# A change to a kernel

A Trainium2 kernel in raw Bass. Each change is traced through the code before it is run; then its result is given, and at the end why.

## The inputs

From the reference program:

~~~python
kernel_name = 'mk_gnn_resnorm_d2_gnn_r16_c739b2'
~~~

The reference program's inputs, by name, type and shape:

~~~text
x: float32 [6250, 256]
src: int32 [100000]
dst: int32 [100000]
edge_attr_64: float32 [100000, 64]
L0_gnn_W1: float32 [320, 256]
L0_gnn_b1: float32 [256]
L0_gnn_W2: float32 [256, 256]
L0_gnn_b2: float32 [256]
L0_gnn_Wg: float32 [320, 256]
L0_gnn_bg: float32 [256]
L0_gnn_gamma: float32 [256]
L0_gnn_beta: float32 [256]
L1_gnn_W: float32 [256, 256]
L1_gnn_b: float32 [256]
~~~

## The kernel

This version passes the check below. Parts that the changes do not touch are left out, as marked.

~~~python
import math
from contextlib import ExitStack
import numpy as np
import concourse.bass as bass
import concourse.mybir as mybir
P = 128
GROUP = 512
TILES = 4
STEP = 2 * TILES
HOP_SLOTS = 4
HOT_TURNS = 4
HOP_STEP = HOP_SLOTS * TILES
# ... lines 13 to 43 left out
def wait_count(engine, semaphore, count):
    if not isinstance(count, int) or count > 0:
        engine.wait_ge(semaphore, count)
class Dense:
    def __init__(self, nodes, edges, blocks):
# ... lines 49 to 53 left out
        self.runs = [(n, end, many, width) for (n, many, width), (end, *_) in zip(RUNS, RUNS[1:] + ((self.tiles,),))]
        self.units = [(n, many, width) for first, end, many, width in self.runs for n in range(first, end, many)]
        self.shared = sum(n < CARRY_FROM for n, _, _ in self.units)
        self.first, self.last, self.start, self.tile_start = [], [], [0], [0]
        for k in range(SEGMENTS):
            self.first.append(0 if k == 0 else min(u for u, (n, many, _) in enumerate(self.units)
                                                   if self.upper[n + many] >= self.span * k))
            self.last.append(max(u for u, (n, _, _) in enumerate(self.units) if self.lower[n] < self.span * (k + 1)))
# ... lines 62 to 67 left out
    def tiles_of_segment(self, k):
        n, many, _ = self.units[self.last[k]]
# ... lines 70 to 75 left out
    def tile_entries_of(self, e):
        k, (n, many, _) = self.segment(e), self.unit(e)
# ... lines 78 to 82 left out
    def pieces(self, k):
        tiles = self.tiles_of_segment(k)
        e = self.start[k]
        for first, end, many, _ in self.runs:
            first, end = max(first, tiles[0]), min(end, tiles[-1] + 1)
            if first < end:
                yield e, e + (end - first) // many, slice(first, end, many)
# ... lines 90 to 96 left out
    def touches(self, e):
        n, _, width = self.unit(e)
# ... lines 99 to 102 left out
    def banks_of(self, e):
        wide = self.unit(e)[2] * self.per_block > 512
        return [2 * (e % 2), 2 * (e % 2) + 1] if wide else [e % 4]
    def last_in_banks(self, e):
        return max([f for f in range(max(0, e - 6), e) if set(self.banks_of(f)) & set(self.banks_of(e))], default=-1)
    def tensor_cost(self, e):
        _, many, width = self.unit(e)
# ... lines 110 to 112 left out
    def turns(self, groups):
# ... lines 114 to 116 left out
        for _ in range(groups):
# ... lines 118 to 133 left out
def gnn_kernel(nc, x, src, dst, edge_attr, W1, b1, W2, b2, Wg, bg, gamma, beta, Wl, bl, out):
    N, H = x.shape
    E, DE = edge_attr.shape
    KC = H // P
    H2 = 2 * H
    NG = -(-E // GROUP)
# ... lines 140 to 142 left out
    OVERLAP = NG * GROUP - E
# ... lines 144 to 148 left out
    assert KC * P == H and 2 * DE == P and NG % HOP_SLOTS == 0 and R <= P and OVERLAP < GROUP
# ... lines 150 to 156 left out
    entry_of = [e for e in range(NE) for _ in tile_entries[e]]
    DR = DENSE // 2
    SPARSE = NG - DENSE
    WIDEST = max(width for _, _, width in RUNS)
    PITCH = plan.span + WIDEST
    assert DENSE % 2 == 0 and (RUN + 1) * P < 2048 and plan.first[0] == 0 and SHARED < plan.first[1]
    assert all((end - first) % many == 0 for first, end, many, _ in plan.runs)
    assert all(w * NB <= 512 or w % 2 == 0 and w * NB <= 1024 for _, _, w in RUNS)
# ... lines 165 to 168 left out
    w_l_saved = nc.dram_tensor("w_l_saved", (P, KC * H), F32, kind="Internal").ap()
    counts_saved = nc.dram_tensor("counts_saved", (NM - BLOCKS, P, NB, P), F16, kind="Internal").ap()
    with ExitStack() as ctx:
# ... lines 172 to 175 left out
        banks = ctx.enter_context(nc.psum_tensor("banks", [P, 8, 512], F32))
# ... lines 177 to 179 left out
        def at(name, offset, shape, dt=F32):
            return nc.alloc_sbuf_tensor_at(name, shape, dt, offset=arena_at + offset).ap()
        x3_room = at("x3_room", 0, [P, NB * H])
        EDGE_AT = 50176
        w_e_hi = at("w_e_hi", EDGE_AT, [P, H2], F32R)
        w_e_lo = at("w_e_lo", EDGE_AT + 2048, [P, H2], F32R)
        w_2_hi = at("w_2_hi", EDGE_AT + 4096, [P, KC, H], F32R)
        w_2_lo = at("w_2_lo", EDGE_AT + 6144, [P, KC, H], F32R)
        bias_in = at("bias_in", EDGE_AT + 8192, [P, H2])
        bias_core = at("bias_core", 111232, [P, H])
        ea = at("ea", EDGE_AT + 12288, [P, 2, TILES, DE])
        ea_turned_sb = at("ea_turned_sb", EDGE_AT + 14336, [P, 2, GROUP], F32R)
        gate = [at("gate0", EDGE_AT + 18432, [P, TILES, H]), at("gate1", 107136, [P, TILES, H])]
        x_turned_sb = at("x_turned_sb", EDGE_AT + 22528, [P, 2, KC, P])
        HIDDEN_HI_AT = ((75264, 77312), (EDGE_AT + 22528, EDGE_AT + 8192))
        HIDDEN_LO_AT = ((79360, 81408), (EDGE_AT + 10240, 99968))
        hidden_hi, hidden_lo = ([[at(f"{name}{s}{k}", places[s][k], [P, GROUP], F32R) for k in range(KC)] for s in range(2)]
                                for name, places in (("hidden_hi", HIDDEN_HI_AT), ("hidden_lo", HIDDEN_LO_AT)))
# ... lines 198 to 204 stand in the diff
        def scratch(name, k, dt=F32):
            return at(name, 75264 + k * ROW if k < 3 else 99904 + (k - 3) * ROW, [P, ND], dt)
        src_i, low_i, high_i = (scratch(n, k, I32) for k, n in enumerate(("src_i", "low_i", "high_i")))
        dst_c, high_c, min_c, span_c, dense_a = (scratch(n, k + 3) for k, n in enumerate(
            ("dst_c", "high_c", "min_c", "span_c", "dense_a")))
        dense_b, dense_v, dense_n = (scratch(n, k) for k, n in enumerate(("dense_b", "dense_v", "dense_n")))
        assert 75264 + 3 * ROW <= 83456 and 91712 + 4 * NB * WIDEST <= 99904
        parts = at("parts", 0, [P, NB, H2], F16)
        counts = at("counts", EDGE_AT, [P, NB, PITCH], F16)
# ... lines 214 to 217 left out
        h_turned_sb = at("h_turned_sb", LAST_AT + 14336, [P, 2, KC, P])
        w_l_turned = at("w_l_turned", LAST_CODES, [P, KC, H])
# ... lines 220 to 224 left out
        (last_scale, last_mean, last_less, last_shift, less_top, sums, lse) = (
            at(n, 115072 + 224 * k, [P, NB]) for k, n in enumerate(
                ("last_scale", "last_mean", "last_less", "last_shift", "less_top", "sums", "lse")))
        NODE_AT, CODES_AT, CODE_ROOM = 102016, 102784, 1824
        assert 91712 + STEP * HP * 4 <= 99968 and NODE_AT + 608 + 8 * CHUNK <= CODES_AT and KC == 2
        assert EDGE_AT + NB * PITCH * 2 <= NODE_AT and LAST_AT + 16384 <= CODES_AT + 1568
        codes_at = [CODES_AT + CODE_ROOM * n for n in range(CODES)]
        codes = [at(f"codes{n}", where, [P, NB * WIDEST], F16) for n, where in enumerate(codes_at)]
        low_hot = [at(f"low_hot{n}", where + 1568, [P, P], F16) for n, where in enumerate(codes_at)]
# ... lines 234 to 249 left out
        ident = sb("ident", [P, P])
        ones = sb("ones", [P, P])
        iota = sb("iota", [P, P])
        wide = sb("wide", [P, NB * WIDEST], F16)
# ... lines 254 to 257 left out
        pair = 2 * GROUP
# ... lines 259 to 293 left out
        gathered = sb("gathered", [P, 2, TILES, H2])
        start_room = gathered[:, :, :, :].rearrange("p s j n -> p (s j n)")
        w_e = start_room[:, 0:H2]
        w_l = start_room[:, H2:H2 + KC * H].rearrange("p (k n) -> p k n", k=KC)
        w_2 = start_room[:, 2 * H2:3 * H2].rearrange("p (k n) -> p k n", k=KC)
        w_l_store = start_room[:, 3 * H2:3 * H2 + KC * H]
# ... lines 300 to 302 left out
        stats = at("stats", NODE_AT, [P, 2, CHUNK, 6])
        moments = at("moments", NODE_AT + 352, [P, 2, CHUNK, 2])
        squares = at("squares", NODE_AT + 480, [P, 2, CHUNK])
        guess = at("guess", NODE_AT + 544, [P, 2, CHUNK])
        term = at("term", NODE_AT + 608, [P, 2, CHUNK])
        deviation = at("deviation", 106880, [P, 2, 2, CHUNK])
        shift = at("shift", 106880 + 128, [P, 2, CHUNK])
        w_x = room[:, 0:KC * H2].rearrange("p (k n) -> p k n", k=KC)
        msg = room[:, 0:STEP * H].rearrange("p (u n) -> p u n", u=STEP)
        names = """rows_loaded wx_loaded setup_loaded consts_ready iota_made agg_cleared rows_made tables_turned
# ... lines 313 to 319 stand in the diff
        slow_begun part_free
        codes_ready column_cleared built strip_ready evac_done column_added
        far_signed far_free far_ready far_spread far_hot far_gathered far_copied
        h_turned h_ready logits_done logit_rows logit_top expd y_added y_stats y_moments lse_ready
        y_deviation y_shift y_ready_act y_ready_dve""".split()
        S = {n: sem(n) for n in names}
        for c in range(NC):
            S[f"x_loaded{c}"] = sem(f"x_loaded{c}")
            S[f"x3_moved{c}"] = sem(f"x3_moved{c}")
            S[f"scaled{c}"] = sem(f"scaled{c}")
        for k in range(2):
            for n in ("hot_ready scattered agg_added slow_hot slow_scattered slow_added multiplied dense_half "
                      "dense_added part_upper part_ready").split():
                S[f"h{k}_{n}"] = sem(f"h{k}_{n}")
            for n in ("p_gathered", "ea_loaded", "hop_stored", "y_stored"):
# ... lines 335 to 348 left out
                step(g // 2, g % 2)
            with engine.Fori(1, R - 3) as i:
                for s in range(2):
                    step(i, s)
            for g in range(NG - 6, last):
                step(g // 2, g % 2)
        def msg_of(table, s, half):
            return table[:, TILES * s + 2 * half:TILES * s + 2 * half + 2, 0:H]
        def at_group(stage, i, s, lag):
# ... lines 358 to 363 stand in the diff
            rows = table[:, w:w + 1, 0:columns] if isinstance(w, int) else table[:, ds(w, 1), 0:columns]
            return rows.rearrange("p a n -> p (a n)")
        HOP_PAIRS = (2 * PAIRED - DENSE) // 2
        assert 0 < 2 * HOP_PAIRS <= SPARSE
        def add_of(turn):
            return turn // 2 if turn < 2 * HOP_PAIRS else turn - HOP_PAIRS
        def opens_bank(turn):
            return turn == 0 or add_of(turn) != add_of(turn - 1)
        def closes_bank(turn):
# ... lines 373 to 383 left out
        def chunk_pieces(c):
            first = CHUNK * c
            whole = CHUNK - (c == NC - 1)
            pieces = [(slice(P * first, P * (first + whole)), slice(0, P), slice(first, first + whole))]
            if whole < CHUNK:
                pieces.append((slice(P * (NB - 1), N), slice(0, TAIL), slice(NB - 1, NB)))
            return pieces
        def whole_rows(c):
            return slice(P * CHUNK * c, P * CHUNK * (c + 1))
        def chunk_copies(c):
            return len(chunk_pieces(c))
        complete = [2 * math.ceil((math.ceil(E * math.sqrt(P * CHUNK * (c + 1) / N) / GROUP) + MARGIN) / 2)
# ... lines 396 to 430 left out
        def dense_until(c):
            return max([i + 1 for i, m in enumerate(late_blocks) if m // CHUNK == c], default=0)
# ... lines 433 to 456 left out
        def at_chunk(stage, half, lag, first=0):
# ... lines 458 to 496 left out
        def _(sp):
            def load_rows(to, of):
                sp.dma_start(to, of).then_inc(S["rows_loaded"], 16)
            def load_x(c):
                for rows, parts_of, tiles in chunk_pieces(c):
                    sp.dma_start(agg[parts_of, tiles, 0:H], by_block(x, rows)).then_inc(S[f"x_loaded{c}"], 16)
            pairs = 2 * GROUP
            main, full = EDGE_ROWS * pairs, (R - 1) * pairs
            for rows, index in ((dst_rows, dst), (src_rows, src)):
                load_rows(rows[0:EDGE_ROWS, :, :], index[0:main].rearrange("(r s e) -> r s e", s=2, e=GROUP))
                load_rows(rows[EDGE_ROWS:R - 1, :, :], index[main:full].rearrange("(r s e) -> r s e", s=2, e=GROUP))
                load_rows(rows[R - 1:R, 0, :], index[full:full + GROUP].rearrange("(r e) -> r e", r=1))
                load_rows(rows[R - 1:R, 1, :], index[E - GROUP:E].rearrange("(r e) -> r e", r=1))
            for c in range(NC - 1):
                load_x(c)
            sp.wait_ge(S["agg_cleared"], 1)
            load_x(NC - 1)
            sp.wait_ge(S["w_copied"], 1)
            sp.dma_start(w_l_saved, w_l_store).then_inc(S["w_l_stored"], 16)
            sp.wait_ge(S["fits_known"], 1)
            sp.wait_ge(S["agg_cleared"], 2)
            for c in range(NC):
                for rows, parts_of, tiles in chunk_pieces(c):
# ... lines 520 to 526 stand in the diff
                else:
                    rows = edge_attr[ds(GROUP * g, GROUP), :]
                sp.dma_start(ea[:, s, :, :], rows.rearrange("(p j) d -> p j d", j=TILES)).then_inc(
                    S[f"ea_loaded{s}"], 16)
            def store_parts(k, c):
                sp.wait_ge(S[f"h{k}_part_ready"], parts_until(k, c))
                for rows, parts_of, tiles in chunk_pieces(c):
                    sp.dma_start(by_block(hop_table[k], rows), parts[parts_of, tiles, :]).then_inc(S[f"hop_stored{k}"], 16)
            def keep_x3(c):
                sp.wait_ge(S["node_rows"], rows_until(c))
                if c == NC - 1:
                    sp.wait_ge(S["node_work"], NODE_END - OWN_ROWS)
                sp.dma_start(by_block(x3_saved, whole_rows(c)), x3[:, CHUNK * c:CHUNK * (c + 1), :]).then_inc(
                    S[f"x3_moved{c}"], 16)
            def load_edges(first, last):
                with sp.Fori(first, last) as i:
                    for s in range(2):
                        load_ea(i, s)
            in_order = sp.value_load(fits[0:1, 0:1], min_val=0, max_val=1)
            with sp.If(in_order):
# ... lines 547 to 565 left out
            with sp.Else():
# ... lines 567 to 575 left out
            for m in range(KEPT_BLOCKS):
                j = m % BLOCKS
                sp.wait_ge(S["evac_done"], plan.complete(m) + 1)
                sp.wait_ge(S["column_added"], added(plan.complete(m) + 1))
                sp.dma_start(counts_saved[m], counts[:, 0:NB, P * j:P * (j + 1)]).then_inc(S[f"counts_kept{j}"], 16)
            for c in in_turn:
                store_parts(1, c)
            def load_x3(q):
                c = LAST[q]
                sp.wait_ge(S[f"x3_moved{c}"], 16 * (chunk_copies(c) + KEPT))
                if q < NC - 1:
                    wait_count(sp, S[f"y_stored{q % 2}"], 16 * (q // 2))
                else:
                    sp.wait_ge(S["h1_multiplied"], NM)
                sp.dma_start(last_rows(q), by_block(x3_saved, whole_rows(c))).then_inc(S[f"x3_moved{c}"], 16)
            sp.wait_ge(S["h0_multiplied"], NM)
            sp.wait_ge(S["w_l_stored"], 16)
            sp.dma_start(w_l_turned.rearrange("p k n -> p (k n)"), w_l_saved).then_inc(S["final_loaded"], 16)
            sp.dma_start(bias_l, bl.partition_broadcast(P)).then_inc(S["final_loaded"], 16)
            for kept in range(BLOCKS):
                sp.wait_ge(S[f"counts_kept{kept}"], 16 * (KEPT_BLOCKS // BLOCKS))
            loaded = 0
            for i in range(KEPT_BLOCKS):
                if i == 0:
                    sp.wait_ge(S["part_free"], NC)
                elif i < RING:
                    sp.wait_ge(S["h1_multiplied"], BLOCKS)
                else:
# ... lines 604 to 606 left out
                    sp.wait_ge(S["h1_multiplied"], BLOCKS + i - RING + 1)
                wait_count(sp, S[f"counts_back{i % RING}"], 16 * (i // RING))
                sp.dma_start(ring[:, i % RING, :, :], counts_saved[late_blocks[BLOCKS + i]]).then_inc(
# ... lines 610 to 614 left out
            for j in range(RING):
                sp.wait_ge(S[f"counts_back{j}"], 16 * len(range(j, KEPT_BLOCKS, RING)))
            for q in range(loaded, NC):
                load_x3(q)
            for s in range(2):
                sp.wait_ge(S[f"y_stored{s}"], 16 * sum(chunk_copies(LAST[q]) for q in range(s, NC, 2)))
        @block.gpsimd
        def _(pool):
            nc.gpsimd.memset(agg[:, NB - 1, :], 0.0).then_inc(S["agg_cleared"], 1)
            nc.gpsimd.memset(ident[:, :], 0.0).then_inc(S["iota_made"], 1)
            nc.gpsimd.iota(iota_i, pattern=[[1, P]], base=0, channel_multiplier=0).then_inc(S["iota_made"], 1)
            nc.gpsimd.iota(block_i, pattern=[[-P, NB]], base=0, channel_multiplier=0).then_inc(S["iota_made"], 1)
            nc.gpsimd.iota(place_i[:, :], pattern=[[1, 1]], base=0, channel_multiplier=1).then_inc(S["iota_made"], 1)
            nc.gpsimd.iota(wide_i, pattern=[[1, NB * WIDEST]], base=0, channel_multiplier=0).then_inc(
                S["iota_made"], 1)
            pool.wait_ge(S["iota_made"], 5)
            nc.gpsimd.affine_select(out=ident[:, :], in_=ident[:, :], compare_op=ALU.not_equal, fill=1.0, base=0,
# ... lines 632 to 638 left out
            if OVERLAP:
                for table in (1, 2):
                    rows = index_rows[0:R, table, 1, :]
                    nc.gpsimd.affine_select(
                        out=rows, in_=rows, compare_op=ALU.is_ge, fill=-1.0, base=(R - 1) * 2 * GROUP - OVERLAP,
                        pattern=[[1, GROUP]], channel_multiplier=-2 * GROUP).then_inc(S["pool_masked"], 1)
# ... lines 645 to 654 left out
            def add_beta(c):
# ... lines 656 to 658 left out
                nc.gpsimd.tensor_tensor(tiles, tiles, beta_all.unsqueeze(1).to_broadcast([P, CHUNK, H]),
# ... lines 660 to 666 left out
            def lower_msg(g):
                pool.wait_ge(S["msg_upper"], 2 * g + 1)
                nc.gpsimd.tensor_tensor(msg_of(msg_lo, g % 2, 0), msg_of(msg, g % 2, 0), msg_of(msg_hi, g % 2, 0).bitcast(F32),
                                        ALU.subtract).then_inc(S["msg_split0"], 1)
            for g in range(NG):
                if g >= 4:
                    lower_msg(g - 4)
                gather(p_table, gathered, 2, 0, "p_gathered", (("hidden_product", KC), ("gate_seeded", 2)), g)
# ... lines 675 to 683 left out
        def _(pe):
            pe.wait_ge(S["consts_ready"], 2)
            def turn_x(t):
# ... lines 687 to 691 left out
                for k in range(KC):
                    last = nc.tensor.transpose(banks[:, t % 2, k * P:(k + 1) * P],
                                               agg[:, t, k * P:(k + 1) * P], ident[:, :])
                last.then_inc(S["xa_turned"], 1)
            def product_x(t):
                pe.wait_ge(S["xa_ready"], t + 1)
                wait_count(pe, S["p_ready"], t - 1)
                for k in range(KC):
                    last = nc.tensor.matmul(banks[:, 2 + t % 2, :], x_turned_sb[:, t % 2, k, :], w_x[:, k, :],
                                            start=k == 0, stop=k == KC - 1)
                last.then_inc(S["p_product"], 1)
            def turn_table(table):
# ... lines 704 to 708 left out
                for s in range(2):
                    for j in range(TILES):
                        last = nc.tensor.transpose(banks[:, 6 + s, j * R:(j + 1) * R],
                                                   index_rows[0:R, table, s, j:GROUP:TILES], ident[0:R, 0:R])
                last.then_inc(S["tables_turned"], 1)
            def turn_dense():
                pe.wait_ge(S["tables_copied"], 3)
                for bank, table in ((6, 0), (7, 2)):
                    for n in range(STEP):
                        last = nc.tensor.transpose(
                            banks[:, bank, n * DR:(n + 1) * DR],
                            index_rows[0:DR, table, n // TILES, n % TILES * P:(n % TILES + 1) * P], ident[0:DR, 0:DR])
                last.then_inc(S["dense_turned"], 1)
            def spread_bases():
# ... lines 723 to 725 left out
                nc.tensor.transpose(banks[0:1, 4, 2 * P:2 * P + R], span_max[0:R, :], ident[0:R, 0:R]).then_inc(
# ... lines 727 to 733 left out
            def turn_w():
                pe.wait_ge(S["setup_loaded"], 16 * SETUP_LOADS)
                for o in range(KC):
                    for k in range(KC):
                        at = (k * KC + o) * P
                        last = nc.tensor.transpose(banks[:, 5, at:at + P], w_l[:, o, k * P:(k + 1) * P], ident[:, :])
# ... lines 740 to 751 left out
                    turn_w()
                if t >= 1:
                    product_x(t - 1)
            pe.wait_ge(S["p_ready"], NB)
            pe.wait_ge(S["w_copied"], 1)
            pe.wait_ge(S["tables_copied"], 3)
            pe.wait_ge(S["fits_known"], 1)
            pe.wait_ge(S["w_split"], 2)
            for bank in range(2, 6):
# ... lines 761 to 771 stand in the diff
                pe.wait_ge(S[f"p_gathered{s}"], 16 * TILES * (turn + 1))
                for k in range(KC):
                    columns = slice(k * P, (k + 1) * P)
                    wait_count(pe, S["hidden_ready"], 2 * g + k - 1)
# ... lines 776 to 789 stand in the diff
            def core_product(turn, s, g):
                pe.wait_ge(S["hidden_ready"], KC * (g + 1))
# ... lines 792 to 798 stand in the diff
                                                    start=False, stop=n == len(products) - 1, skip_group_check=True)
                    last.then_inc(S["core_done"], 1)
            def scatter(turn, s, g):
                pe.wait_ge(S["hot_ready"], g + 1)
                opens, closes = not (in_pair(g) and s), not (in_pair(g) and not s)
                if opens:
                    wait_count(pe, S["agg_added"], adds_until(g))
                for j in range(TILES):
                    u = TILES * s + j
                    if j % 2 == 0:
# ... lines 809 to 829 left out
            def edge_steps(scatter_stage, looped):
                def step(i, s):
                    at_group(core_product, i, s, 0)
                    at_group(hidden_product, i, s, 2)
                    at_group(gate_product, i, s, 2)
                    at_group(scatter_stage, i, s, -1)
                    at_group(turn_ea, i, s, 4)
# ... lines 837 to 841 left out
            def build(e):
                of = plan.banks_of(e)
                wait_count(pe, S["evac_done"], plan.last_in_banks(e) + 1)
                for a in tile_entries[e]:
                    code, low, columns = codes_of(a)
                    each = columns // len(of)
# ... lines 848 to 850 left out
                    for n, bank in enumerate(of):
# ... lines 852 to 858 left out
            with pe.If(in_order):
                edge_steps(scatter, False)
                pe.wait_ge(S["hidden_ready"], KC * NG)
# ... lines 862 to 918 left out
            def turn_h(n):
# ... lines 920 to 924 left out
                for k in range(KC):
                    last = nc.tensor.transpose(banks[:, turn_bank(n), k * P:(k + 1) * P],
                                               agg[:, tile_of(n), k * P:(k + 1) * P], ident[:, :])
                last.then_inc(S["h_turned"], 1)
            def logits(n):
# ... lines 930 to 933 left out
                for k in range(KC):
                    last = nc.tensor.matmul(banks[:, logit_bank(n), 0:H], h_turned_sb[:, n % 2, k, :],
                                            w_l_turned[:, k, :], start=k == 0, stop=k == KC - 1)
# ... lines 937 to 984 left out
            def scatter_everywhere(k, g, spread_by, rows_of):
                pe.sem_inc(S["slow_begun"], 1)
                with pe.Fori(0, NB) as w:
                    pe.wait_ge(S[f"h{k}_slow_hot"], g * NB + w + 1)
                    for j in range(TILES):
                        of = rows_of(j)
                        for n, rows in enumerate(of):
# ... lines 992 to 1029 left out
        def _(act):
            def load(to, of, done):
                act.dma_start(to, of).then_inc(S[done], 16)
            for n, w in enumerate((W1, Wg)):
                cols = slice(n * H, (n + 1) * H)
# ... lines 1035 to 1037 left out
            for n, w in enumerate((W1, Wg)):
                cols = slice(n * H, (n + 1) * H)
                load(w_e[0:DE, cols], w[H:H + DE, :], "setup_loaded")
                load(w_e[DE:P, cols], w[H:H + DE, :], "setup_loaded")
# ... lines 1042 to 1044 left out
            for to, of in ((gamma_all, gamma), (beta_all, beta)):
                load(to, of.partition_broadcast(P), "setup_loaded")
            def copy_x(t):
                act.wait_ge(S["xa_turned"], t + 1)
                wait_count(act, S["p_product"], t - 1)
                nc.scalar.copy(x_turned_sb[:, t % 2, :, :].rearrange("p k n -> p (k n)"),
                               banks[:, t % 2, 0:H]).then_inc(S["xa_ready"], 1)
            def store_p(t):
                act.wait_ge(S["p_ready"], t + 1)
                count = P if t < NB - 1 else TAIL
                act.dma_start(p_table[P * t:P * t + count, :], p_t[0:count, t % P_SLOTS, :]).then_inc(
                    S[f"p_stored{t % P_SLOTS}"], 16)
            for t in range(NB + 2):
                if t < NB:
# ... lines 1059 to 1072 stand in the diff
                        wait_count(act, S["core_done"], 2 * (g - 1))
                    act.wait_ge(S["hidden_product"], 2 * g + k + 1)
                    nc.scalar.activation(hidden_hi[s][k], banks[:, k, :], ACT.Relu).then_inc(S["hidden_upper"], 1)
                return stage
            def upper_msg(half):
                def stage(turn, s, g):
                    act.wait_ge(S["msg_ready"], 2 * g + half + 1)
                    nc.scalar.copy(msg_of(msg_hi, s, half), msg_of(msg, s, half)).then_inc(S["msg_upper"], 1)
                return stage
            def seed_core(turn, s, g):
                for half in range(2):
                    wait_count(act, S["msg_ready"], 2 * g + half - 1)
                    nc.scalar.copy(banks[:, 4 + half, :].rearrange("p (j n) -> p j n", j=2),
                                   bias_core.unsqueeze(1).to_broadcast([P, 2, H])).then_inc(S["core_seeded"], 1)
# ... lines 1087 to 1093 left out
            def seed_gate(turn, s, g):
                act.wait_ge(S[f"p_gathered{s}"], 16 * TILES * (turn + 1))
                for half in range(2):
                    wait_count(act, S["gate_ready"], 2 * g + half - 1)
                    nc.scalar.copy(banks[:, 2 + half, :].rearrange("p (j n) -> p j n", j=2),
                                   gathered[:, s, 2 * half:2 * half + 2, H:H2]).then_inc(S["gate_seeded"], 1)
# ... lines 1100 to 1110 left out
                first = OWN_ROWS if c == NC - 1 else 0
                for j in range(first, CHUNK):
                    normed_row(c, j)
                for j in range(first, CHUNK):
                    scaled_row(c, j)
            def node_rows_at(g):
                for c in range(NC - 2):
                    j = g - begins[c + 1]
                    if 0 <= j < CHUNK:
                        normed_row(c, j)
# ... lines 1121 to 1128 stand in the diff
                at_group(upper_msg(0), i, s, 0)
                at_group(upper_hidden(0), i, s, 2)
                at_group(upper_msg(1), i, s, 0)
                at_group(upper_hidden(1), i, s, 2)
                at_group(seed_core, i, s, 1)
                at_group(open_gate, i, s, 2)
            def upper_rows(c):
                tiles = slice(CHUNK * c, CHUNK * (c + 1))
                act.wait_ge(S["node_scaled"], rows_until(c))
# ... lines 1138 to 1142 left out
            def upper_hop_rows(c):
                tiles = slice(CHUNK * c, CHUNK * (c + 1))
# ... lines 1145 to 1152 left out
            def load_bases(first):
                if first < NE:
                    _, values = nc.values_load_multi_w_load_instructions(
                        code_base_i[0:1, first:min(first + BASES, NE)], engines=[mybir.EngineType.Activation], min_val=0,
                        max_val=plan.span, skip_runtime_bounds_check_because="VectorE clamps code_base to 0 to plan.span")
                    coming.extend(values)
            def evacuate(e):
# ... lines 1160 to 1164 left out
                if shared:
                    wait_count(act, S["column_added"], e - STRIPS + 1)
                    nc.scalar.copy(strips[:, e % STRIPS, :], banks[:, plan.banks_of(e)[0], 0:NB]).then_inc(
# ... lines 1168 to 1177 left out
                nc.scalar.copy(in_blocks_of(e, coming.pop(0) + shared, width - shared), product_of(e, int(shared))).then_inc(
                    S["evac_done"], 1)
            def copy_h(n):
                act.wait_ge(S["h_turned"], n + 1)
                wait_count(act, S["logits_done"], n - 1)
                nc.scalar.copy(h_turned_sb[:, n % 2, :, :].rearrange("p k n -> p (k n)"),
# ... lines 1184 to 1189 left out
            def roots(q):
                of = slice(CHUNK * q, CHUNK * (q + 1))
# ... lines 1192 to 1246 left out
        def _(dve):
# ... lines 1248 to 1255 left out
            nc.vector.tensor_copy(iota[:, :], iota_i)
            nc.vector.tensor_copy(wide[:, :], wide_i)
# ... lines 1258 to 1267 left out
            nc.vector.tensor_tensor(tile_span[0:R, :], tile_top[0:R, :], tile_min[0:R, :], ALU.subtract)
# ... lines 1269 to 1272 left out
            then(nc.vector.tensor_tensor(span_f[0:R, :], top_f[0:R, :], base_f[0:R, :], ALU.subtract))
            nc.vector.tensor_reduce(span_max[0:R, :], span_f[0:R, :], AX.X, ALU.max).then_inc(S["rows_made"], 1)
            dve.wait_ge(S["consts_ready"], 1)
            for s in range(2):
                last = nc.vector.tensor_scalar(base_rows[0:R, s, :], ident[0:R, 0:R], base_f[0:R, s:s + 1], None, ALU.mult)
            last.then_inc(S["base_spread"], 1)
            for of, to in ((tile_min, min_rows), (tile_span, span_rows)):
                last = nc.vector.tensor_tensor(to[0:DR, :, :], ident[0:DR, 0:DR].unsqueeze(1).to_broadcast([DR, STEP, DR]),
                                               of[0:DR, :].unsqueeze(2).to_broadcast([DR, STEP, DR]), ALU.mult)
# ... lines 1282 to 1313 left out
            def prepare_codes():
# ... lines 1315 to 1319 left out
                for first, end, many, _ in plan.runs:
                    if many > 1:
                        of_unit = min_c[:, first:end].rearrange("p (u j) -> p u j", j=many)
                        then(nc.vector.tensor_copy(of_unit[:, :, 1:many], of_unit[:, :, 0:1].to_broadcast(
                            [P, (end - first) // many, many - 1])))
            def code_segment(k):
                of = plan.tiles_of_segment(k)
                tiles, ours = slice(of[0], of[-1] + 1), slice(plan.tile_start[k], plan.tile_start[k + 1])
# ... lines 1328 to 1330 left out
                for e, end, firsts in plan.pieces(k):
                    nc.vector.tensor_scalar(code_base[:, e:end], min_c[:, firsts], start, 0.0, ALU.subtract, ALU.max)
# ... lines 1333 to 1335 left out
                then(nc.vector.tensor_tensor(code, dst_c[:, tiles], base, ALU.subtract))
# ... lines 1337 to 1357 left out
            def check_positions():
                then(nc.vector.memset(bad, 0.0))
                for lag, op in ((-SLACK, ALU.is_lt), (SLACK, ALU.is_gt)):
# ... lines 1361 to 1365 left out
                    if lag < 0:
                        then(nc.vector.tensor_tensor(expected, least, some, ALU.subtract))
            def check_spans():
                then(nc.vector.tensor_tensor(some, least, spans, ALU.add))
                for first, end, many, width in plan.runs:
                    of = tile_no[:, 0:(end - first) // many]
                    then(nc.vector.tensor_tensor(of, some[:, first + many - 1:end:many], least[:, first:end:many], ALU.subtract))
# ... lines 1373 to 1375 left out
                before, after = slice(CARRY_FROM - 2, ND - 2), slice(CARRY_FROM, ND)
                then(nc.vector.tensor_tensor(tile_no[:, before], some[:, before], least[:, after], ALU.subtract))
                accuse(CARRY_FROM - 2, ND - 2, tile_no[:, before], 0.0, ALU.is_ge)
                then(nc.vector.tensor_tensor(some[:, 0:ND - 1], some[:, 0:ND - 1], least[:, 1:ND], ALU.subtract))
                accuse(0, ND - 1, some[:, 0:ND - 1], 0.0, ALU.is_gt)
            def check_steps():
                for first, end, many, width in plan.runs:
                    count = (end - first) // many - (end == ND)
                    of = some[:, 0:count]
                    then(nc.vector.tensor_tensor(of, least[:, first + many:first + many * count + 1:many],
                                                 least[:, first:first + many * count:many], ALU.subtract))
                    accuse(0, count, of, width, ALU.is_ge)
                then(nc.vector.tensor_tensor(some[:, 0:ND - RUN], least[:, RUN:ND], least[:, 0:ND - RUN], ALU.subtract))
                accuse(0, ND - RUN, some[:, 0:ND - RUN], 0.0, ALU.is_le)
            def decide():
# ... lines 1391 to 1396 left out
                for k in range(SEGMENTS):
                    for e, end, firsts in plan.pieces(k):
                        nc.vector.tensor_scalar(some[:, e:end], expected[:, firsts], plan.span * float(k), 0.0, ALU.subtract,
# ... lines 1400 to 1425 left out
            def split_weights():
                dve.wait_ge(S["setup_loaded"], 16 * SETUP_LOADS)
                then(nc.vector.tensor_copy(w_e_hi[:, :], w_e[:, :]))
                nc.vector.tensor_tensor(w_e_lo[:, :], w_e[:, :], w_e_hi[:, :].bitcast(F32), ALU.subtract).then_inc(
                    S["w_split"], 1)
                then(nc.vector.tensor_copy(w_2_hi[:, :, :], w_2))
                nc.vector.tensor_tensor(w_2_lo[:, :, :], w_2, w_2_hi[:, :, :].bitcast(F32), ALU.subtract).then_inc(
# ... lines 1433 to 1461 left out
                    code_segment((t - CHUNK - 15) // 2)
                if t == CHUNK + 15 + 2 * SEGMENTS:
                    finish_codes()
                    mark_covered()
                    decide()
                bias_p(t)
            for s in range(P_SLOTS):
                dve.wait_ge(S[f"p_stored{s}"], 16 * -(-(NB - s) // P_SLOTS))
            dve.wait_ge(S["p_product"], NB)
# ... lines 1471 to 1479 stand in the diff
                    nc.vector.scalar_tensor_tensor(out=hidden_lo[s][k], in0=banks[:, k, :], scalar=0.0,
                                                   in1=hidden_hi[s][k].bitcast(F32), op0=ALU.max,
                                                   op1=ALU.subtract).then_inc(S["hidden_ready"], 1)
                return stage
            def message(turn, s, g):
                wait_count(dve, S["scattered"], g - 1)
                for half in range(2):
                    dve.wait_ge(S["core_done"], 2 * g + half + 1)
                    dve.wait_ge(S["gate_ready"], 2 * g + half + 1)
                    nc.vector.tensor_tensor(msg_of(msg, s, half), banks[:, 4 + half, :].rearrange("p (j n) -> p j n", j=2),
                                            gate[s][:, 2 * half:2 * half + 2, :], ALU.mult).then_inc(S["msg_ready"], 1)
            def lower_msg(turn, s, g):
                dve.wait_ge(S["msg_upper"], 2 * g + 2)
                nc.vector.tensor_tensor(msg_of(msg_lo, s, 1), msg_of(msg, s, 1), msg_of(msg_hi, s, 1).bitcast(F32),
                                        ALU.subtract).then_inc(S["msg_split1"], 1)
            def one_hot(turn, s, g):
# ... lines 1496 to 1502 stand in the diff
                if in_pair(g):
                    if s == 0:
                        return
                    s, g, end = 0, g - 1, g + 1
                else:
                    end = g + 1
                at = base_row[0:1, s, turn:turn + 1] if isinstance(turn, int) else base_row[0:1, s, ds(turn, 1)]
                row = dve.value_load(at, min_val=0, max_val=NB - 1)
                dve.wait_ge(S["scattered"], end)
# ... lines 1512 to 1517 left out
            def add_anywhere(turn, s, g):
                with dve.Fori(0, NB) as w:
                    dve.wait_ge(S["slow_added"], g * NB + w + 1)
                    for j in range(TILES):
                        last = nc.vector.tensor_scalar(hot[:, TILES * s + j, :], iota[:, :], column(dst_t, TILES * g + j),
                                                       column(block_starts, w), ALU.subtract, ALU.is_equal)
                    last.then_inc(S["slow_hot"], 1)
                    dve.wait_ge(S["slow_scattered"], g * NB + w + 1)
                    where = block_of(agg, w, HD)
                    nc.vector.tensor_tensor(where, where, banks[:, 6, 0:HD], ALU.add).then_inc(S["slow_added"], 1)
                dve.wait_ge(S["slow_added"], (g + 1) * NB + 1)
                dve.sem_inc(S["agg_added"], 1)
# ... lines 1530 to 1536 stand in the diff
            def worked(c, q):
                dve.wait_ge(S["node_work"], NODE_PIECES * c + q + 1)
            def newton(c, q, first, table, of):
                n = q - first
                worked(c, q - 1)
                if n == 0:
                    return nc.vector.tensor_single_scalar(term[:, 0:of, :].bitcast(I32), table.bitcast(I32), 1,
                                                          ALU.arith_shift_right)
                if n == 1:
                    return nc.vector.tensor_scalar(guess[:, 0:of, :].bitcast(I32), term[:, 0:of, :].bitcast(I32), -1.0,
# ... lines 1547 to 1554 left out
                to = deviation[:, c % 2, 0:of, :] if n == 10 else guess[:, 0:of, :]
                return nc.vector.scalar_tensor_tensor(out=to, in0=term[:, 0:of, :], scalar=1.5, in1=guess[:, 0:of, :],
                                                      op0=ALU.add, op1=ALU.mult)
            def node_piece(c, q):
                L = CHUNK
                n, j = q // L, q % L
                tiles = slice(L * c, L * (c + 1))
# ... lines 1562 to 1579 left out
                if n == 0:
                    rows = agg[:, L * c + j, 0:H]
                    return nc.vector.scalar_tensor_tensor(out=rows, in0=rows, scalar=moments[:, 0, j, 0:1], in1=gamma_all,
                                                          op0=ALU.subtract, op1=ALU.mult)
# ... lines 1584 to 1618 left out
            def lower_rows(k, c, tiles):
                dve.wait_ge(S[f"h{k}_part_upper"], parts_until(k, c))
                nc.vector.scalar_tensor_tensor(out=parts[:, tiles, H:H2], in0=agg[:, tiles, 0:H], scalar=UPPER,
                                               in1=parts[:, tiles, 0:H], op0=ALU.mult, op1=ALU.subtract).then_inc(
                    S[f"h{k}_part_ready"], tiles.stop - tiles.start)
            def lower_chunk(k, c):
                lower_rows(k, c, slice(CHUNK * c, CHUNK * (c + 1)))
            def node_in_edges(g, place_in):
# ... lines 1627 to 1633 left out
                for c in range(EARLY):
                    tile = 6 * (g - lower_at[c]) + place_in
                    if 0 <= tile < CHUNK:
                        lower_rows(0, c, slice(CHUNK * c + tile, CHUNK * c + tile + 1))
            def step_in_order(i, s):
                known = isinstance(i, int)
                def node_work_at(place_in):
                    if known:
                        node_in_edges(2 * i + s, place_in)
# ... lines 1643 to 1649 stand in the diff
                node_work_at(2)
                at_group(lower_hidden(0), i, s, 2)
                at_group(lower_hidden(1), i, s, 2)
                node_work_at(3)
                node_work_at(4)
                node_work_at(5)
            first_of = {}
            def make_codes(a):
                if a >= NA:
# ... lines 1659 to 1663 left out
                code, low, columns = codes_of(a)
                wait_count(dve, S["built"], a - CODES + 2)
                nc.vector.tensor_scalar(low[:, :], wide[:, 0:P], low_c[:, n:n + 1], None, ALU.is_equal)
                u = e - SHARED
                if a == tile_entries[e][0] and u >= 0 and u % CARRIES == 0:
                    many = min(CARRIES, NE - e)
                    nc.vector.tensor_tensor(carry[:, u // CARRIES % 2, 0:many, :],
                                            wide[:, 0:NB].unsqueeze(1).to_broadcast([P, many, NB]),
                                            carry_c[:, u:u + many].unsqueeze(2).to_broadcast([P, many, NB]), ALU.is_equal)
                nc.vector.tensor_scalar(code[:, 0:columns], wide[:, 0:columns], code_c[:, a:a + 1], None,
# ... lines 1674 to 1691 left out
            def hot_hop(k, turn):
# ... lines 1693 to 1697 left out
                nc.vector.tensor_tensor(hot_half[:, first:first + TILES, :],
                                        wide[:, 0:P].unsqueeze(1).to_broadcast([P, TILES, P]),
                                        lo_t[:, t:t + TILES].unsqueeze(2).to_broadcast([P, TILES, P]),
# ... lines 1701 to 1715 left out
            def add_dense(k, i):
# ... lines 1717 to 1719 left out
                for half, done in ((0, "dense_half"), (1, "dense_added")):
# ... lines 1721 to 1726 left out
                    last.then_inc(S[f"h{k}_{done}"], 1)
# ... lines 1728 to 1753 left out
            def finish(q):
                of, rows = slice(CHUNK * q, CHUNK * (q + 1)), last_rows(q)
                dve.wait_ge(S["lse_ready"], q + 1)
                then(nc.vector.tensor_tensor(last_less[:, of], less_top[:, of], lse[:, of], ALU.subtract))
                then(nc.vector.tensor_tensor(last_mean[:, of], last_moments[:, of, 0], last_less[:, of], ALU.add))
                nc.vector.tensor_tensor(last_less[:, of], last_less[:, of], last_mean[:, of], ALU.subtract)
# ... lines 1760 to 1841 left out
            def gather_far(k, g):
                far = hot[:, TILES, :]
                for j in range(TILES):
# ... lines 1845 to 1847 left out
                    nc.vector.tensor_scalar(far, ident[:, :], -1.0, None, ALU.mult).then_inc(S["far_signed"], 1)
# ... lines 1849 to 1863 left out
            def add_everywhere(k, g, spread_by, scale):
                hop_of = f"h{k}_"
                dve.sem_inc(S["slow_begun"], 1)
                with dve.Fori(0, NB) as w:
                    dve.wait_ge(S[hop_of + "slow_added"], g * NB + w + 1)
                    for j in range(TILES):
                        last = nc.vector.tensor_scalar(spread_by[:, j, :], iota[:, :], column(dst_t, TILES * g + j),
                                                       column(block_starts, w), ALU.subtract, ALU.is_equal)
# ... lines 1872 to 1947 left out
~~~

## The check

Each version is built for the chip and then run in the instruction-level simulator with its race detector on. The run must end, and the outputs must be finite and agree with the reference within bounds. A version can fail by a data race, a semaphore race, a deadlock, NaN or inf, wrong values, a read of memory that it has not written, or a refusal by the build. The simulator fills memory that was never written with NaN and refuses most reads of bytes that still belong to an earlier tile.

## Change 1, to the kernel above

~~~diff
--- before.py
+++ after.py
@@ -198,7 +198,6 @@
         room = at("room", 83456, [P, STEP * HP])
         msg_lo = at("msg_lo", 83456, [P, STEP, H], F32R)
         msg_hi = at("msg_hi", 91712, [P, STEP, HP], F32R)
-        ea_split = at("ea_split", 102784, [P, 2, TILES, 2, DE], F32R)
         p_t = at("p_t", 91712, [P, P_SLOTS, H2])
         wide_i = at("wide_i", 91712, [P, NB * WIDEST], I32)
         ROW = 4 * ND
@@ -313,7 +312,7 @@
         tables_copied w_turned w_copied w_split base_spread base_turned fits_known pool_masked self_dve
         dense_turned dense_copied min_spread min_turned beta_added
         xa_turned xa_ready p_product p_ready banks_opened
-        ea_rounded ea_split ea_turned ea_ready hidden_product hidden_upper hidden_ready
+        ea_turned ea_upper ea_ready hidden_product hidden_upper hidden_ready
         gate_product gate_seeded gate_ready core_seeded core_done msg_ready msg_upper msg_split0 msg_split1 hot_ready scattered agg_added
         slow_hot slow_scattered slow_added
         node_work node_rows node_scaled dinv_squared counts_cleared w_l_stored final_loaded
@@ -358,6 +357,9 @@
             turn, slot = i + (s + lag) // 2, (s + lag) % 2
             if not isinstance(turn, int) or 0 <= 2 * turn + slot < NG:
                 stage(turn, slot, 2 * turn + slot)
+        def turned_at(j):
+            return slice((j % 2 * 2 + j // 2) * P, (j % 2 * 2 + j // 2 + 1) * P)
+        raw_halves = ((slice(0, DE), slice(0, 2 * P), slice(DE, P)), (slice(DE, P), slice(2 * P, GROUP), slice(0, DE)))
         def column(table, t):
             return table[:, t:t + 1] if isinstance(t, int) else table[:, ds(t, 1)]
         def block_of(table, w, columns):
@@ -520,7 +522,7 @@
                     sp.dma_start(x3[parts_of, tiles, :], by_block(x, rows)).then_inc(S[f"x3_moved{c}"], 16)
             def load_ea(i, s):
                 g = 2 * i + s
-                wait_count(sp, S["ea_split"], g - 1)
+                wait_count(sp, S["ea_turned"], g - 1)
                 if isinstance(g, int):
                     e0 = min(GROUP * g, E - GROUP)
                     rows = edge_attr[e0:e0 + GROUP, :]
@@ -761,11 +763,10 @@
                 last = nc.tensor.matmul(banks[:, bank, :], ident[:, :], bias_in[:, :], start=True, stop=True)
             last.then_inc(S["banks_opened"], 1)
             def turn_ea(turn, s, g):
-                pe.wait_ge(S["ea_split"], g + 1)
+                pe.wait_ge(S[f"ea_loaded{s}"], 16 * (turn + 1))
                 wait_count(pe, S["ea_ready"], g)
-                for j in range(TILES):
-                    last = nc.tensor.transpose(banks[:, 7, j * P:(j + 1) * P],
-                                               ea_split[:, s, j, :, :].bitcast(F32).rearrange("p b d -> p (b d)"), ident[:, :])
+                for j in range(TILES // 2):
+                    last = nc.tensor.transpose(banks[:, 7, j * P:(j + 1) * P], ea[:, s, 2 * j:2 * j + 2, :].rearrange("p b d -> p (b d)"), ident[:, :])
                 last.then_inc(S["ea_turned"], 1)
             def hidden_product(turn, s, g):
                 pe.wait_ge(S["ea_ready"], g + 1)
@@ -776,14 +777,14 @@
                     nc.tensor.matmul(banks[:, k, :], w_e_hi[:, columns], ea_turned_sb[:, s, :], start=True, stop=False)
                     nc.tensor.matmul(banks[:, k, :], w_e_lo[:, columns], ea_turned_sb[:, s, :], start=False, stop=False)
                     for j in range(TILES):
-                        last = nc.tensor.matmul(banks[:, k, j * P:(j + 1) * P], gathered[:, s, j, columns], ident[:, :],
+                        last = nc.tensor.matmul(banks[:, k, turned_at(j)], gathered[:, s, j, columns], ident[:, :],
                                                 start=False, stop=j == TILES - 1, is_transpose=True)
                     last.then_inc(S["hidden_product"], 1)
             def gate_product(turn, s, g):
                 for half in range(2):
                     pe.wait_ge(S["gate_seeded"], 2 * g + half + 1)
                     for j in range(2 * half, 2 * half + 2):
-                        to, lhs = banks[:, 2 + half, j % 2 * H:(j % 2 + 1) * H], ea_turned_sb[:, s, j * P:(j + 1) * P]
+                        to, lhs = banks[:, 2 + half, j % 2 * H:(j % 2 + 1) * H], ea_turned_sb[:, s, turned_at(j)]
                         nc.tensor.matmul(to, lhs, w_e_hi[:, H:H2], start=False, stop=False, skip_group_check=True)
                         last = nc.tensor.matmul(to, lhs, w_e_lo[:, H:H2], start=False, stop=True, skip_group_check=True)
                     last.then_inc(S["gate_product"], 1)
@@ -792,7 +793,7 @@
                 for half in range(2):
                     pe.wait_ge(S["core_seeded"], 2 * g + half + 1)
                     for j in range(2 * half, 2 * half + 2):
-                        products = [(a[s][k][:, j * P:(j + 1) * P], b[:, k, :]) for k in range(KC)
+                        products = [(a[s][k][:, turned_at(j)], b[:, k, :]) for k in range(KC)
                                     for a, b in ((hidden_hi, w_2_hi), (hidden_hi, w_2_lo), (hidden_lo, w_2_hi))]
                         for n, (lhs, rhs) in enumerate(products):
                             last = nc.tensor.matmul(banks[:, 4 + half, j % 2 * H:(j % 2 + 1) * H], lhs, rhs,
@@ -1059,14 +1060,12 @@
                     copy_x(t)
                 if t >= 2:
                     store_p(t - 2)
-            def round_ea(turn, s, g):
-                act.wait_ge(S[f"ea_loaded{s}"], 16 * (turn + 1))
-                wait_count(act, S["ea_turned"], g - 1)
-                nc.scalar.copy(ea_split[:, s, :, 0, :], ea[:, s, :, :]).then_inc(S["ea_rounded"], 1)
-            def copy_ea(turn, s, g):
+            def upper_ea(turn, s, g):
                 act.wait_ge(S["ea_turned"], g + 1)
                 wait_count(act, S["gate_product"], 2 * (g - 1))
-                nc.scalar.copy(ea_turned_sb[:, s, :], banks[:, 7, :]).then_inc(S["ea_ready"], 1)
+                for rows, columns, _ in raw_halves:
+                    nc.scalar.copy(ea_turned_sb[rows, s, columns], banks[rows, 7, 0:2 * P]).then_inc(
+                        S["ea_upper"], 1)
             def upper_hidden(k):
                 def stage(turn, s, g):
                     if k == 0:
@@ -1121,8 +1120,7 @@
                     if 1 <= j <= CHUNK:
                         scaled_row(c, j - 1)
             def step(i, s, in_order=True):
-                at_group(copy_ea, i, s, 3)
-                at_group(round_ea, i, s, 5)
+                at_group(upper_ea, i, s, 3)
                 if in_order and isinstance(i, int):
                     node_rows_at(2 * i + s)
                 at_group(seed_gate, i, s, 2)
@@ -1471,9 +1469,11 @@
             dve.wait_ge(S["agg_cleared"], 4)
             nc.vector.tensor_copy(msg_hi[:, :, H:HP], ones[:, 0:2 * STEP].rearrange("p (u n) -> p u n", u=STEP))
             def lower_ea(turn, s, g):
-                dve.wait_ge(S["ea_rounded"], g + 1)
-                nc.vector.tensor_tensor(ea_split[:, s, :, 1, :], ea[:, s, :, :], ea_split[:, s, :, 0, :].bitcast(F32),
-                                        ALU.subtract).then_inc(S["ea_split"], 1)
+                for half, (rows, columns, others) in enumerate(raw_halves):
+                    dve.wait_ge(S["ea_upper"], 2 * g + half + 1)
+                    last = nc.vector.tensor_tensor(ea_turned_sb[others, s, columns], banks[rows, 7, 0:2 * P],
+                                                   ea_turned_sb[rows, s, columns].bitcast(F32), ALU.subtract)
+                last.then_inc(S["ea_ready"], 1)
             def lower_hidden(k):
                 def stage(turn, s, g):
                     dve.wait_ge(S["hidden_upper"], 2 * g + k + 1)
@@ -1496,7 +1496,7 @@
                 wait_count(dve, S["scattered"], g - 1)
                 columns = (lo_t[:, TILES * g:TILES * (g + 1)] if isinstance(g, int) else lo_t[:, ds(TILES * g, TILES)])
                 nc.vector.tensor_tensor(hot_window[:, TILES * s:TILES * (s + 1), :],
-                                        iota[:, :].unsqueeze(1).to_broadcast([P, TILES, P]),
+                                        wide[:, 0:P].unsqueeze(1).to_broadcast([P, TILES, P]),
                                         columns.unsqueeze(2).to_broadcast([P, TILES, P]),
                                         ALU.is_equal).then_inc(S["hot_ready"], 1)
             def add_window(turn, s, g):
@@ -1530,7 +1530,7 @@
             def step_anywhere(i, s):
                 at_group(add_anywhere, i, s, -2)
                 at_group(lower_msg, i, s, -1)
-                at_group(lower_ea, i, s, 5)
+                at_group(lower_ea, i, s, 3)
                 at_group(message, i, s, 0)
                 at_group(lower_hidden(0), i, s, 2)
                 at_group(lower_hidden(1), i, s, 2)
@@ -1643,7 +1643,7 @@
                 at_group(add_window, i, s, -2)
                 at_group(lower_msg, i, s, -1)
                 node_work_at(0)
-                at_group(lower_ea, i, s, 5)
+                at_group(lower_ea, i, s, 3)
                 node_work_at(1)
                 at_group(message, i, s, 0)
                 at_group(one_hot, i, s, 0)
~~~

### Trace

1. The hunks, in order.
- SBUF tensor `ea_split` at 102784 is removed.
- Semaphores `ea_rounded` and `ea_split` go; `ea_upper` is added.
- `turned_at(j)` and `raw_halves` are new index helpers.
- SP `load_ea` waits on `ea_turned` instead of `ea_split`.
- PE `turn_ea` waits on `ea_loaded{s}` and makes two transposes of raw `ea` into bank 7, columns 0:256.
- `hidden_product`, `gate_product` and `core_product` slice by `turned_at(j)`.
- ACT `round_ea` and `copy_ea` become `upper_ea`: two copies from bank 7 into `ea_turned_sb`, each adding 1 to `ea_upper`.
- DVE `lower_ea` reads bank 7 and `ea_turned_sb`, writes the other partition half, and increments `ea_ready`; its lag goes from 5 to 3.
- `one_hot` reads `wide[:, 0:P]` (F16) instead of `iota`.

2. Layout. `2 * DE == P` gives DE = 64; KC == 2 gives H = 256. Transpose j takes `ea[:, s, 2j:2j+2, :]`, a [128, 128] block. Bank 7 then holds: columns 0:128 with tile 0 on partitions 0:64 and tile 1 on 64:128; columns 128:256 with tile 2 on 0:64 and tile 3 on 64:128. Half 0 of `raw_halves` copies partitions 0:64 to columns 0:256 (tiles 0, 2). Half 1 copies partitions 64:128 to columns 256:512 (tiles 1, 3). `turned_at` gives j=0 → 0:128, j=1 → 256:384, j=2 → 128:256, j=3 → 384:512. Does that match? Tile 1 lies at 256:384 and tile 2 at 128:256, so it does. Tiles 1 and 3 have upper and lower parts on swapped halves, and `w_e[0:DE, cols]` and `w_e[DE:P, cols]` are loaded from the same rows `w[H:H + DE, :]`, so the contraction is unchanged. `hidden_product` writes the gathered rows at `turned_at(j)` and `core_product` reads the hidden tensors there. The values agree.

3. Who writes `ea_turned_sb[:, s, :]` before PE reads it? ACT writes (0:64, 0:256) and (64:128, 256:512); DVE writes (64:128, 0:256) and (0:64, 256:512). All four quarters are covered. Only bank 7 columns 0:256 are read, and both transposes write them. No unwritten bytes are read.

4. Bank 7, ACT against DVE, for g = 0. ACT: `act.wait_ge(S["ea_turned"], 1)`, then copy A0 reads `banks[0:64, 7, 0:256]` (`ea_upper` = 1), then copy A1 reads `banks[64:128, 7, 0:256]` (`ea_upper` = 2). DVE: D0 waits for `ea_upper` ≥ 1 and reads `banks[0:64, 7, 0:256]`; D1 waits for ≥ 2 and reads `banks[64:128, 7, 0:256]`. D0 follows A0, D1 follows both copies. Nothing orders D0 against A1: both are released by the end of A0, and both read bank 7. Is that a bank conflict? D0 touches quadrants 0 and 1, A1 quadrants 2 and 3. The Trainium skill, page "PSUM — Partial Sum Buffer", states that two engines collide on the same bank and 32-partition quadrant, reads included, and that the same pairs on different quadrants of one bank ran clean. The quadrants are disjoint, so by that rule the pair is legal. The same page calls guarding by whole bank the simple version; which granularity the race detector applies, the Trainium skill does not say.

5. Bank 7, PE against its readers. `turn_ea(g)` has `wait_count(pe, S["ea_ready"], g)`. `ea_ready` reaches g at completion of D1 of group g−1. D1 waited for `ea_upper` ≥ 2g, so both ACT copies are done. D0 carries no increment of its own and stands before D1 on the vector queue, which that page gives as strict FIFO; the two write disjoint bytes. For g = 1 the wait is 1, for g = 10 it is 10, for the last group NG−1. The write to bank 7 is ordered after its readers.

6. `ea` slots. Removed with `round_ea`: the waits on `ea_loaded{s}` and `ea_turned` ≥ g−1. The first moves to PE: group g = 2·turn + s waits for 16·(turn+1), the former count. `ea` now has one reader, the transposes. `load_ea(g)` overwrites slot s, last read by group g−2, and `ea_turned` ≥ g−1 means groups 0 to g−2 are transposed: g = 2 needs 1, g = 3 needs 2. The same chain keeps one load in flight per `ea_loaded{s}`, since transposing g−2 required its full 16. The second removed wait guarded `ea_split`, which is gone.

7. `ea_turned_sb` slot reuse. `upper_ea(g)` keeps `wait_count(act, S["gate_product"], 2 * (g - 1))`: g = 2 needs 2, the end of group 0's gate matmuls, which PE issues after `hidden_product` of that group. DVE's writes follow through `ea_upper`. DVE's reads of slot s in group g−2 precede `ea_ready`, which `hidden_product(g−2)` waited on, so they precede the gate count too. `gate_product` has no wait on `ea_ready`, but stands behind `hidden_product` of the same group, which has it. Ordered.

8. `ea_upper` counts. ACT alone increments it, two per group; the waits are 1, 2 for g = 0 and 21, 22 for g = 10. `upper_ea(g+1)` needs `ea_turned` ≥ g+2, which needs `ea_ready` ≥ g+1, so ACT cannot run ahead of DVE's waits. Each wait has one increment that meets it.

9. Deadlock. At step n PE issues core(n), hidden(n+2), gate(n+2), scatter(n−1), turn_ea(n+4). ACT begins with upper_ea(n+3), needing turn_ea(n+3) and gate(n+1), both from PE step n−1. DVE issues add_window(n−2), lower_msg(n−1), lower_ea(n+3), message(n), one_hot(n), lower_hidden(n+2), with node work between them. lower_ea(n+3) needs only ACT's first stage of step n. turn_ea(n+4) needs `ea_ready` ≥ n+4 from lower_ea(n+3); the DVE edge stages before it need scatter(n−2) and ACT's upper_msg(n−1), from earlier steps, and `node_work_at(0)` before it waits on DVE's own earlier work and on ACT and Pool work of earlier steps. hidden(n+2) needs lower_ea(n+2) from DVE step n−1. No cycle forms. The first step index of the loops is in lines left out; lag 3 is the lag `copy_ea` had on ACT and lies below the former 5, so group 0 is reached by any start that reached lag 5. SP's load positions are partly left out as well.

10. Operand legality. In `lower_ea`, one input is PSUM and one SBUF, both starting at the same partition, so the limit of one PSUM input holds and there are not two SBUF inputs in different quadrants. The output starts 64 partitions away from the inputs. The Trainium skill, page "VectorE: DVE Perf Modes", lists the compiler's comparison of start partitions for SBUF inputs only, and its model tracks read and write start quadrants separately. Starts 0 and 64 are quadrant boundaries. That a 64-partition shifted output is accepted is likely but not stated. The transposes take fp32 `ea` with fp32 `ident`, contiguous over `(b d)`.

11. `one_hot`. `wide` is written once by `nc.vector.tensor_copy(wide[:, :], wide_i)` at the start of the DVE program, from an iota 0, 1, 2, …; values 0 to 127 are exact in F16. Many vector instructions and `then(...)` waits lie between that write and this read. `lo_t` is declared in lines left out; the vector engine computes in fp32, so the comparison gives the same result for either dtype.

12. Weighing. No fault is certain from the printed lines. The riskiest new access is D0's read of bank 7 beside A1's read of the same bank; `raw_halves` closes it by putting them on partitions 0:64 and 64:128. A detector working per bank would report a conflict in group 0. Second comes a refusal of the shifted output. The forecast is a pass, with those two risks open.

Verdict before the run: it passes the check (chance of passing: 62 in 100).

### Result

The version passed the check. It also gave the right result on a Trainium2 chip.

## Why change 1 passed

A near version failed with a data race:

~~~text
PsumBankConflict: PSUM bank conflict (core 0): Activation READ(banks) and the earlier PE WRITE(banks) both use PSUM bank 7, partitions 0-31, and nothing orders them: the earlier instruction is PE instruction #252 and engine Activation is only synchronized with PE instructions through #250.
Prior Instruction I-6143 :  PE Matmult out=[dt.float32@banks_set+3968:[[4096, 128], [1, 128]]] in=[dt.float32@ident_set:[[128, 128], [1, 128]], dt.float32@ea_56_set+384:[[512, 128], [1, 128]]] start_tensor_calc=True stop_tensor_calc=True is_transpose=True tile_size=(128, 128) tile_position=(0, 0)  update:S[ea_turned]++1
[cut]
~~~

From that version to this one:

~~~diff
--- before.py
+++ after.py
@@ -765,7 +765,7 @@
             def turn_ea(turn, s, g):
                 pe.wait_ge(S[f"ea_loaded{s}"], 16 * (turn + 1))
-                wait_count(pe, S["ea_ready"], g - 1)
+                wait_count(pe, S["ea_ready"], g)
                 for j in range(TILES // 2):
-                    last = nc.tensor.transpose(banks[:, 7, (2 * s + j) * P:(2 * s + j + 1) * P], ea[:, s, 2 * j:2 * j + 2, :].rearrange("p b d -> p (b d)"), ident[:, :])
+                    last = nc.tensor.transpose(banks[:, 7, j * P:(j + 1) * P], ea[:, s, 2 * j:2 * j + 2, :].rearrange("p b d -> p (b d)"), ident[:, :])
                 last.then_inc(S["ea_turned"], 1)
             def hidden_product(turn, s, g):
@@ -1065,5 +1065,5 @@
                 wait_count(act, S["gate_product"], 2 * (g - 1))
                 for rows, columns, _ in raw_halves:
-                    nc.scalar.copy(ea_turned_sb[rows, s, columns], banks[rows, 7, 2 * P * s:2 * P * (s + 1)]).then_inc(
+                    nc.scalar.copy(ea_turned_sb[rows, s, columns], banks[rows, 7, 0:2 * P]).then_inc(
                         S["ea_upper"], 1)
             def upper_hidden(k):
@@ -1472,5 +1472,5 @@
                 for half, (rows, columns, others) in enumerate(raw_halves):
                     dve.wait_ge(S["ea_upper"], 2 * g + half + 1)
-                    last = nc.vector.tensor_tensor(ea_turned_sb[others, s, columns], banks[rows, 7, 2 * P * s:2 * P * (s + 1)],
+                    last = nc.vector.tensor_tensor(ea_turned_sb[others, s, columns], banks[rows, 7, 0:2 * P],
                                                    ea_turned_sb[rows, s, columns].bitcast(F32), ALU.subtract)
                 last.then_inc(S["ea_ready"], 1)
~~~

Bank 7 is the riskiest place: the change has both ACT and DVE reading it between PE's transposes. The line that holds it is `wait_count(pe, S["ea_ready"], g)` in `turn_ea`. `ea_ready` reaches g only when the second subtraction of group g−1 completes, and that one waited for `ea_upper` ≥ 2g, so both ACT copies are done before PE writes the bank again.

The near version waited for `g - 1` and alternated columns 0:256 and 256:512 of bank 7 by slot. PE could then transpose group g while ACT still read group g−1 from the other half. The message names PE write I-6143 at `banks_set+3968`: 3968 − 7·512 = 384, columns 384:512, so s = 1, j = 1. `ea_56_set+384` agrees: 256 + 128. The ACT read is likely an `upper_ea` copy of the preceding slot-0 group, columns 0:256; its `ea_turned` wait covers only its own group's transposes.

The rule comes from the Trainium skill, page "PSUM — Partial Sum Buffer", and the message agrees: two engines must be ordered per bank and 32-partition quadrant, even on disjoint columns. Transposes write all 128 partitions, so column halves give no double buffer. The unordered ACT and DVE reads are legal because `raw_halves` puts them on partitions 64:128 and 0:64.

The trace in hindsight. The forecast was right. Step 5 decided it, tying `wait_count(pe, S["ea_ready"], g)` to the readers of bank 7; step 4 closed the ACT and DVE pair by quadrant. The result settles both open doubts: the detector accepted the disjoint-quadrant reads, and its message for the near version names "partitions 0-31"; the build accepted the output shifted by 64 partitions, and the chip run gave the right result. Step 9 rested on left-out loop starts and SP load positions, step 11 on the left-out declaration of `lo_t`, and step 10 marked the shifted output as a guess.

To carry over. When a change adds readers of a PSUM bank that PE rewrites each trip, check that PE's wait before the write covers every reader of the previous trip. Disjoint columns of one bank do not separate two engines; disjoint 32-partition quadrants do.
